# Moving the square root of the final layer norm from the scalar engine to the GPSIMD engine, with an exponent operand and a scalar-engine step in the last block

A Trainium2 kernel in raw Bass, reviewed for correctness before it was run.

## The reference

~~~python
import numpy as np
import jax
import jax.numpy as jnp
def _softmax(x, axis=-1):
    return jax.nn.softmax(x, axis=axis)
def _gelu(x):
    return jax.nn.gelu(x, approximate=True)
def _silu(x):
    return jax.nn.silu(x)
def _sigmoid(x):
    return jax.nn.sigmoid(x)
def _layernorm(x, axis=-1, eps=1e-05):
    m = jnp.mean(x, axis=axis, keepdims=True)
    v = jnp.var(x, axis=axis, keepdims=True)
    return (x - m) / jnp.sqrt(v + eps)
def _scatter_add(tgt, idx, src, axis=0):
    return tgt.at[idx].add(src)
def _segment_sum(src, seg, n):
    return jax.ops.segment_sum(src, seg, n)
kernel_name = 'mk_gnn_resnorm_d2_gnn_r32_fb142f'
def setup_inputs(seed: int=0):
    np.random.seed(seed)
    _w = jnp.asarray
    def _rec_inputs():
        import jax
        import jax.numpy as jnp
        _gk = jax.random.key(seed)
        x = -0.0009044 + 1 * jax.random.normal(jax.random.fold_in(_gk, 1), (3125, 160), jnp.float32)
        src = jax.random.randint(jax.random.fold_in(_gk, 2), (100000,), 0, 3125, jnp.int32)
        dst = jax.random.randint(jax.random.fold_in(_gk, 3), (100000,), 0, 3125, jnp.int32)
        _o = jnp.argsort(dst, stable=True)
        src = src[_o]
        dst = dst[_o]
        edge_attr_3 = 0.00047201 + 1.00023 * jax.random.normal(jax.random.fold_in(_gk, 12), (100000, 3), jnp.float32)
        edge_attr_4 = -0.000149047 + 1.00006 * jax.random.normal(jax.random.fold_in(_gk, 13), (100000, 4), jnp.float32)
        edge_attr_64 = 0.000279952 + 1.00013 * jax.random.normal(jax.random.fold_in(_gk, 14), (100000, 64), jnp.float32)
        edge_attr_8 = 0.000735704 + 1.0001 * jax.random.normal(jax.random.fold_in(_gk, 15), (100000, 8), jnp.float32)
        node_vec1 = jax.random.uniform(jax.random.fold_in(_gk, 17), (3125, 1), jnp.float32, 0.0, 1)
        return (x, src, dst, edge_attr_3, edge_attr_4, edge_attr_64, edge_attr_8, node_vec1)
    x, src, dst, edge_attr_3, edge_attr_4, edge_attr_64, edge_attr_8, node_vec1 = _rec_inputs()
    def _L0_gnn_setup():
        import jax, jax.numpy as jnp
        import numpy as np
        N_NODES = 10000
        N_EDGES = 10000
        NUM_NEIGHBORS = 32.0
        INV_SQRT3 = 1.0 / np.sqrt(3.0)
        def _fctp_scalar_attr(xs, xv, Ws, Wv, a):
            out_s = xs @ Ws * (a / np.sqrt(xs.shape[1]))[:, None]
            out_v = jnp.einsum('nuc,uw->nwc', xv, Wv) * (a / np.sqrt(xv.shape[1]))[:, None, None]
            return (out_s, out_v)
        key = jax.random.key(seed)
        ks = jax.random.split(key, 16)
        f32 = jnp.float32
        return {'node_input': jax.random.normal(ks[0], (N_NODES, 160), f32), 'node_attr': jnp.ones((N_NODES, 1), f32), 'edge_attr': jax.random.normal(ks[1], (N_EDGES, 4), f32), 'edge_scalar_attr': jax.random.normal(ks[2], (N_EDGES, 8), f32), 'Wsc0': jax.random.normal(ks[3], (64, 64), f32), 'Wsc1': jax.random.normal(ks[4], (32, 32), f32), 'Wl1_0': jax.random.normal(ks[5], (64, 64), f32), 'Wl1_1': jax.random.normal(ks[6], (32, 32), f32), 'Wfc1': jax.random.normal(ks[7], (8, 64), f32), 'Wfc2': jax.random.normal(ks[8], (64, 64), f32), 'Wfc3': jax.random.normal(ks[9], (64, 192), f32), 'Wl2_s': jax.random.normal(ks[10], (96, 64), f32), 'Wl2_v': jax.random.normal(ks[11], (96, 32), f32), 'Wa': jax.random.normal(ks[12], (96, 1), f32), 'edge_src': jax.random.randint(ks[13], (N_EDGES,), 0, N_NODES), 'edge_dst': jax.random.randint(ks[14], (N_EDGES,), 0, N_NODES)}
    _L0_gnn_all = _L0_gnn_setup()
    _L0_gnn_in = {k: v for k, v in _L0_gnn_all.items() if k in ('Wsc0', 'Wsc1', 'Wl1_0', 'Wl1_1', 'Wfc1', 'Wfc2', 'Wfc3', 'Wl2_s', 'Wl2_v', 'Wa')}
    del _L0_gnn_all
    def _L1_gnn_setup():
        import jax, jax.numpy as jnp
        import numpy as np
        N_NODES = 10000
        N_EDGES = 10000
        MUL0, MUL1 = (64, 32)
        EDGE_DIM = 64
        W_NUMEL = 224
        DENOM = 32.0
        SQRT3 = 3.0 ** 0.5
        INV_SQRT3 = 1.0 / SQRT3
        INV_SQRT2 = 2.0 ** (-0.5)
        def _forward(node_feature, edge_attr, edge_feature, W_skip0, W_skip1, W_nl0, W_nl1, W_fc1, W_fc2, W_out_s, W_out_v, edge_index):
            N = node_feature.shape[0]
            E = edge_attr.shape[0]
            s = node_feature[:, :MUL0]
            v = node_feature[:, MUL0:].reshape(N, MUL1, 3)
            skip_s = s @ W_skip0
            skip_v = jnp.einsum('nmi,mk->nki', v, W_skip1)
            s = s @ W_nl0
            v = jnp.einsum('nmi,mk->nki', v, W_nl1)
            rhat = edge_attr / jnp.linalg.norm(edge_attr, axis=-1, keepdims=True)
            sh1 = SQRT3 * rhat
            w = jax.nn.relu(edge_feature @ W_fc1) @ W_fc2
            w0, w1, w2, w3, w4 = jnp.split(w, [64, 128, 160, 192], axis=-1)
            src, dst = (edge_index[0], edge_index[1])
            xs = s[dst]
            xv = v[dst]
            out0a = w0 * xs
            out0b = w3 * (jnp.einsum('emi,ei->em', xv, sh1) * INV_SQRT3)
            out1a = (w1 * xs)[:, :, None] * sh1[:, None, :]
            out1b = w2[:, :, None] * xv
            out1c = w4[:, :, None] * (jnp.cross(xv, sh1[:, None, :]) * INV_SQRT2)
            tp = jnp.concatenate([out0a, out0b, out1a.reshape(E, -1), out1b.reshape(E, -1), out1c.reshape(E, -1)], axis=-1)
            agg = jax.ops.segment_sum(tp, src, num_segments=N) / DENOM
            agg_s = agg[:, :96]
            agg_v = agg[:, 96:].reshape(N, 128, 3)
            out_s = agg_s @ W_out_s + skip_s
            out_v = jnp.einsum('nmi,mk->nki', agg_v, W_out_v) + skip_v
            fs = jax.nn.silu(out_s[:, :MUL0])
            gate = jax.nn.sigmoid(out_s[:, MUL0:MUL0 + 32])
            gv = gate[:, :, None] * out_v
            return jnp.concatenate([fs, gv.reshape(N, -1)], axis=-1)
        key = jax.random.key(seed)
        ks = jax.random.split(key, 12)
        def lin(k, fi, fo):
            return jax.random.normal(k, (fi, fo), jnp.float32) / np.float32(np.sqrt(fi))
        return {'node_feature': jax.random.normal(ks[0], (N_NODES, MUL0 + 3 * MUL1), jnp.float32), 'edge_attr': jax.random.normal(ks[1], (N_EDGES, 3), jnp.float32), 'edge_feature': jax.random.normal(ks[2], (N_EDGES, EDGE_DIM), jnp.float32), 'W_skip0': lin(ks[3], MUL0, 96), 'W_skip1': lin(ks[4], MUL1, 32), 'W_nl0': lin(ks[5], MUL0, MUL0), 'W_nl1': lin(ks[6], MUL1, MUL1), 'W_fc1': lin(ks[7], EDGE_DIM, 64), 'W_fc2': lin(ks[8], 64, W_NUMEL), 'W_out_s': lin(ks[9], 96, 96), 'W_out_v': lin(ks[10], 128, 32), 'edge_index': jax.random.randint(ks[11], (2, N_EDGES), 0, N_NODES)}
    _L1_gnn_all = _L1_gnn_setup()
    _L1_gnn_in = {k: v for k, v in _L1_gnn_all.items() if k in ('W_skip0', 'W_skip1', 'W_nl0', 'W_nl1', 'W_fc1', 'W_fc2', 'W_out_s', 'W_out_v')}
    del _L1_gnn_all
    return {'x': x, 'src': src, 'dst': dst, 'edge_attr_3': edge_attr_3, 'edge_attr_4': edge_attr_4, 'edge_attr_64': edge_attr_64, 'edge_attr_8': edge_attr_8, 'node_vec1': node_vec1, 'L0_gnn_Wsc0': _L0_gnn_in['Wsc0'], 'L0_gnn_Wsc1': _L0_gnn_in['Wsc1'], 'L0_gnn_Wl1_0': _L0_gnn_in['Wl1_0'], 'L0_gnn_Wl1_1': _L0_gnn_in['Wl1_1'], 'L0_gnn_Wfc1': _L0_gnn_in['Wfc1'], 'L0_gnn_Wfc2': _L0_gnn_in['Wfc2'], 'L0_gnn_Wfc3': _L0_gnn_in['Wfc3'], 'L0_gnn_Wl2_s': _L0_gnn_in['Wl2_s'], 'L0_gnn_Wl2_v': _L0_gnn_in['Wl2_v'], 'L0_gnn_Wa': _L0_gnn_in['Wa'], 'L1_gnn_W_skip0': _L1_gnn_in['W_skip0'], 'L1_gnn_W_skip1': _L1_gnn_in['W_skip1'], 'L1_gnn_W_nl0': _L1_gnn_in['W_nl0'], 'L1_gnn_W_nl1': _L1_gnn_in['W_nl1'], 'L1_gnn_W_fc1': _L1_gnn_in['W_fc1'], 'L1_gnn_W_fc2': _L1_gnn_in['W_fc2'], 'L1_gnn_W_out_s': _L1_gnn_in['W_out_s'], 'L1_gnn_W_out_v': _L1_gnn_in['W_out_v']}
def reference(x, src, dst, edge_attr_3, edge_attr_4, edge_attr_64, edge_attr_8, node_vec1, L0_gnn_Wsc0, L0_gnn_Wsc1, L0_gnn_Wl1_0, L0_gnn_Wl1_1, L0_gnn_Wfc1, L0_gnn_Wfc2, L0_gnn_Wfc3, L0_gnn_Wl2_s, L0_gnn_Wl2_v, L0_gnn_Wa, L1_gnn_W_skip0, L1_gnn_W_skip1, L1_gnn_W_nl0, L1_gnn_W_nl1, L1_gnn_W_fc1, L1_gnn_W_fc2, L1_gnn_W_out_s, L1_gnn_W_out_v):
    import jax
    import jax.numpy as jnp
    def _L0_gnn_ref(node_input, node_attr, edge_attr, edge_scalar_attr, Wsc0, Wsc1, Wl1_0, Wl1_1, Wfc1, Wfc2, Wfc3, Wl2_s, Wl2_v, Wa, edge_src, edge_dst):
        import jax, jax.numpy as jnp
        import numpy as np
        N_NODES = 10000
        N_EDGES = 10000
        NUM_NEIGHBORS = 32.0
        INV_SQRT3 = 1.0 / np.sqrt(3.0)
        def _fctp_scalar_attr(xs, xv, Ws, Wv, a):
            out_s = xs @ Ws * (a / np.sqrt(xs.shape[1]))[:, None]
            out_v = jnp.einsum('nuc,uw->nwc', xv, Wv) * (a / np.sqrt(xv.shape[1]))[:, None, None]
            return (out_s, out_v)
        N = node_input.shape[0]
        a = node_attr[:, 0]
        xs = node_input[:, :64]
        xv = node_input[:, 64:].reshape(N, 32, 3)
        sc_s, sc_v = _fctp_scalar_attr(xs, xv, Wsc0, Wsc1, a)
        f_s, f_v = _fctp_scalar_attr(xs, xv, Wl1_0, Wl1_1, a)
        h = jax.nn.gelu(edge_scalar_attr @ Wfc1 / np.sqrt(8.0))
        h = jax.nn.gelu(h @ Wfc2 / np.sqrt(64.0))
        w = h @ Wfc3 / np.sqrt(64.0)
        w0, w1, w2, w3 = (w[:, :64], w[:, 64:128], w[:, 128:160], w[:, 160:192])
        gs = f_s[edge_src]
        gv = f_v[edge_src]
        y0 = edge_attr[:, 0]
        y1 = edge_attr[:, 1:4]
        mid0 = w0 * gs * y0[:, None]
        mid1 = w3 * jnp.einsum('euc,ec->eu', gv, y1) * INV_SQRT3
        mid2 = (w1 * gs)[:, :, None] * y1[:, None, :]
        mid3 = w2[:, :, None] * gv * y0[:, None, None]
        inv = 1.0 / np.sqrt(NUM_NEIGHBORS)
        seg = lambda x: jax.ops.segment_sum(x, edge_dst, num_segments=N) * inv
        ns0, ns1, nv2, nv3 = (seg(mid0), seg(mid1), seg(mid2), seg(mid3))
        mid_s = jnp.concatenate([ns0, ns1], axis=1)
        mid_v = jnp.concatenate([nv2, nv3], axis=1)
        out_s = mid_s @ Wl2_s * (a / np.sqrt(96.0))[:, None]
        out_v = jnp.einsum('nuc,uw->nwc', mid_v, Wl2_v) * (a / np.sqrt(96.0))[:, None, None]
        alpha = mid_s @ Wa * (a / np.sqrt(96.0))[:, None]
        res_s = sc_s + alpha * out_s
        res_v = sc_v + alpha[:, :, None] * out_v
        return jnp.concatenate([res_s, res_v.reshape(N, 96)], axis=1)
    def _L1_gnn_ref(node_feature, edge_attr, edge_feature, W_skip0, W_skip1, W_nl0, W_nl1, W_fc1, W_fc2, W_out_s, W_out_v, edge_index):
        import jax, jax.numpy as jnp
        import numpy as np
        N_NODES = 10000
        N_EDGES = 10000
        MUL0, MUL1 = (64, 32)
        EDGE_DIM = 64
        W_NUMEL = 224
        DENOM = 32.0
        SQRT3 = 3.0 ** 0.5
        INV_SQRT3 = 1.0 / SQRT3
        INV_SQRT2 = 2.0 ** (-0.5)
        def _forward(node_feature, edge_attr, edge_feature, W_skip0, W_skip1, W_nl0, W_nl1, W_fc1, W_fc2, W_out_s, W_out_v, edge_index):
            N = node_feature.shape[0]
            E = edge_attr.shape[0]
            s = node_feature[:, :MUL0]
            v = node_feature[:, MUL0:].reshape(N, MUL1, 3)
            skip_s = s @ W_skip0
            skip_v = jnp.einsum('nmi,mk->nki', v, W_skip1)
            s = s @ W_nl0
            v = jnp.einsum('nmi,mk->nki', v, W_nl1)
            rhat = edge_attr / jnp.linalg.norm(edge_attr, axis=-1, keepdims=True)
            sh1 = SQRT3 * rhat
            w = jax.nn.relu(edge_feature @ W_fc1) @ W_fc2
            w0, w1, w2, w3, w4 = jnp.split(w, [64, 128, 160, 192], axis=-1)
            src, dst = (edge_index[0], edge_index[1])
            xs = s[dst]
            xv = v[dst]
            out0a = w0 * xs
            out0b = w3 * (jnp.einsum('emi,ei->em', xv, sh1) * INV_SQRT3)
            out1a = (w1 * xs)[:, :, None] * sh1[:, None, :]
            out1b = w2[:, :, None] * xv
            out1c = w4[:, :, None] * (jnp.cross(xv, sh1[:, None, :]) * INV_SQRT2)
            tp = jnp.concatenate([out0a, out0b, out1a.reshape(E, -1), out1b.reshape(E, -1), out1c.reshape(E, -1)], axis=-1)
            agg = jax.ops.segment_sum(tp, src, num_segments=N) / DENOM
            agg_s = agg[:, :96]
            agg_v = agg[:, 96:].reshape(N, 128, 3)
            out_s = agg_s @ W_out_s + skip_s
            out_v = jnp.einsum('nmi,mk->nki', agg_v, W_out_v) + skip_v
            fs = jax.nn.silu(out_s[:, :MUL0])
            gate = jax.nn.sigmoid(out_s[:, MUL0:MUL0 + 32])
            gv = gate[:, :, None] * out_v
            return jnp.concatenate([fs, gv.reshape(N, -1)], axis=-1)
        return _forward(node_feature, edge_attr, edge_feature, W_skip0, W_skip1, W_nl0, W_nl1, W_fc1, W_fc2, W_out_s, W_out_v, edge_index)
    edge_index = jnp.stack([src, dst])
    x = _layernorm(x + _L0_gnn_ref(x, node_vec1, edge_attr_4, edge_attr_8, L0_gnn_Wsc0, L0_gnn_Wsc1, L0_gnn_Wl1_0, L0_gnn_Wl1_1, L0_gnn_Wfc1, L0_gnn_Wfc2, L0_gnn_Wfc3, L0_gnn_Wl2_s, L0_gnn_Wl2_v, L0_gnn_Wa, src, dst), axis=-1)
    x = _layernorm(x + _L1_gnn_ref(x, edge_attr_3, edge_attr_64, L1_gnn_W_skip0, L1_gnn_W_skip1, L1_gnn_W_nl0, L1_gnn_W_nl1, L1_gnn_W_fc1, L1_gnn_W_fc2, L1_gnn_W_out_s, L1_gnn_W_out_v, edge_index), axis=-1)
    return x
_drawn_inputs = setup_inputs
def setup_inputs(seed=0):
    import zlib
    import numpy as np
    out = dict(_drawn_inputs(seed))
    spreads = {}
    factors = {'edge_attr_4': 2.896,
     'edge_attr_8': 3.07,
     'L0_gnn_Wl1_0': 3.248,
     'L0_gnn_Wl1_1': 3.579,
     'L0_gnn_Wfc1': 3.228,
     'L0_gnn_Wfc2': 3.04,
     'L0_gnn_Wfc3': 3.045,
     'L0_gnn_Wl2_s': 4.572,
     'L0_gnn_Wl2_v': 3.779,
     'L0_gnn_Wa': 2.672}
    for name, (base, spread) in spreads.items():
        noise = np.random.default_rng([zlib.crc32(name.encode()), seed]).standard_normal(out[name].shape)
        drawn = base * np.exp(spread * noise) if base else spread * noise
        out[name] = jnp.asarray(drawn.astype(out[name].dtype))
    for name, factor in factors.items():
        out[name] = (out[name] * factor).astype(out[name].dtype)
    return out
~~~

## The kernel before

This version passed the check below.

Parts that the change does not touch are left out, as marked.

~~~python
from contextlib import ExitStack
import concourse.bass as bass
from concourse import mybir
from concourse.alu_op_type import AluOpType as ALU
F32 = mybir.dt.float32
I32 = mybir.dt.int32
ACT = mybir.ActivationFunctionType
AX = mybir.AxisListType
N, E = 3125, 100000
FT = 5
P = 128
NT = -(-N // P)
NP = NT * P
NC = NT // FT
assert NT % FT == 0
S, V = 64, 32
D = S + 3 * V
G = 4
NGRP = -(-E // (P * G))
NGRP += NGRP % 2
TILES = NGRP * G
EP = TILES * P
GE = G * P
WIN = 24
SWEEP = -(-(N + 1) // WIN)
ACCW = max(NP, N + WIN, SWEEP * WIN)
NTAB = 4
ZROWS = -(-(N + P) // (NGRP // 2))
TROWS = NGRP // 2 * ZROWS
OW = 96 + 96
GW = S + 5 * V
W8 = 8
FW = 288
LW = OW + 1
ROW_PARTS = (range(0, 4), range(4, 7))
ROOT_AT = 10
CHUNK = (0, 32, 160)
WF2_PARTS = ((0, 0, 160, 32), (0, 32, 0, 64), (1, 0, 64, 96), (1, 96, 192, 32),
             (2, 0, 128, 32), (2, 32, 192, 32), (2, 64, 128, 32), (2, 96, 192, 32))
RP = 112
RT = TILES // RP
assert RP * RT == TILES
NPAIR = TILES // 2
EPS = 1e-5
# ... lines 45 to 66 left out
def gnn_kernel(nc, t, out):
    top = ExitStack()
    with top:
        def sb(ctx, name, shape, dt=F32):
            return ctx.enter_context(nc.sbuf_tensor(name, shape, dt))
        def pb(ctx, name, shape, dt=F32):
            return ctx.enter_context(nc.psum_tensor(name, shape, dt))
        def sem(ctx, name):
            return ctx.enter_context(nc.semaphore(name))
# ... lines 76 to 92 left out
        rstd = sb(top, "rstd", [P, NT])
        ntmp = sb(top, "ntmp", [P, 2, NT])
        wf1 = sb(top, "wf1", [P, P])
        wf2 = sb(top, "wf2", [P, 3, P])
# ... lines 97 to 109 left out
        with ExitStack() as c1:
# ... lines 111 to 204 left out
            def _(act):
# ... lines 206 to 208 left out
                act.wait_ge(wn_in, 16 * 8)
                act.activation(w_s2[:, :, :], w_s[:, :, :], ACT.Copy, scale=1.0 / 8.0).then_inc(wn_scaled, 1)
                act.activation(w_v2[:, :, :], w_v[:, :, :], ACT.Copy, scale=float(V) ** -0.5).then_inc(wn_scaled, 1)
                act.wait_ge(a_in, 16)
                for u in range(NT):
                    m, at = divmod(u, FT)
                    if u in (ROOT_AT, ROOT_AT + 9):
                        h = int(u > ROOT_AT)
                        act.wait_ge(dsq_done, h + 1)
                        act.activation(dirn[:, 1, 0:len(ROW_PARTS[h]), :], dirn[:, 0, 0:len(ROW_PARTS[h]), :],
                                       ACT.Sqrt).then_inc(droot_done, 1)
                    act.wait_ge(n_ready, u + 1)
                    if at == 0 and m >= 2:
                        act.wait_ge(f_out[m % 2], 16 * (m // 2))
                    act.activation(frow[:, m % 2, at, :], ps_n[u % 2][:, 0:D], ACT.Copy,
                                   scale=a_col[:, u:u + 1]).then_inc(f_ready, 1)
                    if at == FT - 1:
                        act.wait_ge(f_ready, u + 1)
# ... lines 227 to 313 left out
        with ExitStack() as cs:
# ... lines 315 to 419 left out
            def _(sp):
# ... lines 421 to 479 left out
                for u in range(NT):
# ... lines 481 to 484 left out
                    if at == FT - 1:
                        sp.dma_start(tile_rows(t["tabs"][0], m), skrow[:, m % 2, :, :]).then_inc(y_out[m % 2], 16)
                sp.wait_ge(y_out[0], 16 * (-(-NC // 2)))
                sp.wait_ge(y_out[1], 16 * (NC // 2))
                for r in range(3):
                    sp.wait_ge(feat_out[r], 16 * len(range(r, NT, 3)))
# ... lines 491 to 585 left out
            def _(act):
                act.wait_ge(w_in, 16 * 6)
                act.activation(w3[:, :], w3raw[:, :], ACT.Copy, scale=1.0 / 8.0).then_inc(w3_ok, 1)
                def gelus(u, j, r):
                    act.wait_ge(h1_ready, u + 1)
                    since(act, h2_ready, u - 1)
                    act.activation(h1[:, r % 2, :], ps_h1[:, :], ACT.Gelu_apprx_tanh,
                                   scale=8.0 ** -0.5).then_inc(g1_done, 1)
                    act.wait_ge(h2_ready, u + 1)
                    since(act, w_ready, u - 1)
                    act.activation(h2[:, r % 2, :], ps_h2[:, :], ACT.Gelu_apprx_tanh,
                                   scale=1.0 / 8.0).then_inc(g2_done, 1)
                    if r % 4 == 0 and runs(u + 4, NGRP):
                        since(act, prod_done, u - 8)
# ... lines 600 to 605 left out
                inv = 3072.0 ** -0.5
                act.activation(r_s[0:S, 0, :], r_raw[0:S, 0, 0:65], ACT.Copy, scale=inv).then_inc(r_ok, 1)
                act.activation(r_s[0:96, 1, :], r_raw[0:96, 1, 0:65], ACT.Copy, scale=inv * 3.0 ** -0.5).then_inc(r_ok, 1)
                for c in range(3):
                    act.activation(r_v[S:P, 1 + c, V * c:V * c + V], r_raw[S:P, 3, 0:V], ACT.Copy, scale=inv).then_inc(r_ok, 1)
                act.activation(r_v[0:96, 0, :], r_raw[0:96, 2, :], ACT.Copy, scale=inv).then_inc(r_ok, 1)
                act.wait_ge(r_ok, 6)
                act.drain().then_inc(joined, 1)
                act.wait_ge(joined, 5 * 1)
                def out_rows(u):
# ... lines 616 to 620 left out
                    act.activation(skrow[:, m % 2, at, :], ps_y[u % 2][:, D:D + OW], ACT.Copy).then_inc(y_done, 1)
                for m in range(NC):
                    cols = slice(m * FT * P, (m + 1) * FT * P)
                    for c in range(1, 3):
                        q = slice(V * c, V * c + V)
                        act.activation(acc_c[q, 0, cols], acc_c[q, c, cols], ACT.Copy).then_inc(diag_done, 1)
                for m in range(NC):
                    if m == 1:
                        act.wait_ge(sq_done, 1)
                        act.activation(nrm[:, 1, :], nrm[:, 0, :], ACT.Sqrt).then_inc(root_done, 1)
                    tiles = slice(m * FT, (m + 1) * FT)
                    act.wait_ge(ln_var, m + 1)
                    act.activation(ntmp[:, 0, tiles], ntmp[:, 1, tiles], ACT.Sqrt).then_inc(ln_root, 1)
                    for u in range(m * FT, (m + 1) * FT):
                        act.wait_ge(tr_done, u + 1)
# ... lines 636 to 642 left out
                inv = 1.0 / 32.0
                act.activation(ro_s[0:V, :], ro_raw[0:V, 0, :], ACT.Copy, scale=inv * 3.0 ** -0.5).then_inc(ro_ok, 1)
                act.activation(ro_s[V:S, :], ro_raw[V:S, 0, :], ACT.Copy, scale=inv).then_inc(ro_ok, 1)
                act.activation(ro_s[S:P, :], ro_raw[S:P, 0, :], ACT.Copy, scale=inv).then_inc(ro_ok, 1)
                for k in range(2):
                    for q in range(4):
                        cross = q == 3 or (k == 1 and q == 1)
                        act.activation(ro_v[V * q:V * q + V, k, :], ro_raw[V * q:V * q + V, 1 + k, :], ACT.Copy,
                                       scale=inv * (2.0 ** -0.5 if cross else 1.0)).then_inc(ro_ok, 1)
                act.wait_ge(ro_ok, 11)
                act.drain().then_inc(joined, 1)
# ... lines 654 to 688 left out
            def _(pe):
# ... lines 690 to 734 left out
                def nodes():
# ... lines 736 to 750 left out
                    def project(u):
# ... lines 752 to 757 left out
                        pe.matmul(ps_y[r][:, D + 96:D + OW], xt2_v[:, r, :], wn_v[:, 1, :], start=True,
                                  stop=True).then_inc(y_ready, 1)
                    for m in range(NC + 1):
                        if m < NC:
                            pe.wait_ge(diag_done, 2 * (m + 1))
                            for u in range(m * FT, (m + 1) * FT):
# ... lines 764 to 855 left out
            def _(dve):
# ... lines 857 to 906 left out
                            select(u, r % 2, dcur[:, :], u * SWEEP + n + 1)
                            dve.wait_ge(agg_done, u * SWEEP + n + 1)
                            add_window(r % 2, n * WIN)
                            dve.tensor_scalar(dcur[:, :], dcur[:, :], float(-WIN), None, ALU.add).then_inc(cur_done, 1)
                    steps(dve, NGRP, step, 4, 4)
                def nodes():
                    done = [0]
                    def link(ins):
                        done[0] += 1
                        ins.then_inc(ch, 1)
                        dve.wait_ge(ch, done[0])
                    dve.wait_ge(pidx_ok, 1)
                    link(dve.tensor_scalar(pad_off[:, :], src_f[:, :], -1.0, pidx[:, :], ALU.mult, ALU.add))
                    def updated(u):
                        here, ps = xres[:, u, :], ps_r[u % 3]
                        dve.wait_ge(r_ready, u + 1)
                        dve.tensor_tensor(alpha[:, u:u + 1], ps[:, S:S + 1], a2_col[:, u:u + 1], ALU.mult).then_inc(al_done, 1)
                        dve.wait_ge(al_done, u + 1)
                        dve.scalar_tensor_tensor(here[:, 0:S], ps[:, 0:S], alpha[:, u:u + 1], here[:, 0:S],
                                                 ALU.mult, ALU.add)
                        dve.scalar_tensor_tensor(here[:, S:D], ps[:, 65:161], alpha[:, u:u + 1], here[:, S:D],
                                                 ALU.mult, ALU.add).then_inc(xp_done, 1)
                        dve.wait_ge(xp_done, u + 1)
                        dve.bn_stats(bst[:, u, :], here).then_inc(bs_done, 1)
                    def squares():
                        dve.wait_ge(attr_in, 16)
                        link(dve.tensor_tensor(nrm[:, 0, :], sh[:, :, 0], sh[:, :, 0], ALU.mult))
                        link(dve.tensor_tensor(nrm[:, 1, :], sh[:, :, 1], sh[:, :, 1], ALU.mult))
                        link(dve.tensor_tensor(nrm[:, 0, :], nrm[:, 0, :], nrm[:, 1, :], ALU.add))
                        link(dve.tensor_tensor(nrm[:, 1, :], sh[:, :, 2], sh[:, :, 2], ALU.mult))
                        dve.tensor_tensor(nrm[:, 0, :], nrm[:, 0, :], nrm[:, 1, :], ALU.add).then_inc(sq_done, 1)
                    def inverse():
                        dve.wait_ge(root_done, 1)
                        link(dve.reciprocal(rel_f[:, :], nrm[:, 1, :]))
                    def newton():
                        link(dve.tensor_tensor(nrm[:, 1, :], rel_f[:, :], rel_f[:, :], ALU.mult))
                        link(dve.tensor_tensor(nrm[:, 1, :], nrm[:, 1, :], nrm[:, 0, :], ALU.mult))
                        link(dve.tensor_scalar(nrm[:, 1, :], nrm[:, 1, :], -0.5 * 3.0 ** 0.5, 1.5 * 3.0 ** 0.5, ALU.mult, ALU.add))
                        link(dve.tensor_tensor(rel_f[:, :], rel_f[:, :], nrm[:, 1, :], ALU.mult))
                    def directions():
                        link(dve.tensor_tensor(sh[:, :, :], sh[:, :, :],
                                               rel_f[:, :].unsqueeze(2).to_broadcast([P, TILES, 3]), ALU.mult))
                    parts = (squares, inverse, newton, directions)
                    for m in range(NC):
                        chunk = range(m * FT, (m + 1) * FT)
                        for u in chunk:
                            updated(u)
                        for u in chunk:
                            dve.wait_ge(bs_done, u + 1)
                            dve.bn_aggr(mv[:, u, :], bst[:, u, :]).then_inc(mv_done, 1)
                        dve.wait_ge(mv_done, (m + 1) * FT)
                        layer_norm_scale(dve, link, mv, ntmp, rstd, ln_var, ln_root, slice(m * FT, (m + 1) * FT), m + 1)
                        for u in chunk:
                            dve.tensor_scalar(xres[:, u, :], xres[:, u, :], mv[:, u, 0:1], rstd[:, u:u + 1],
                                              ALU.subtract, ALU.mult).then_inc(x1_done, 1)
                        if m < len(parts):
                            parts[m]()
                def second_layer(sweep):
                    def window_hot(g, r, turn):
                        dve.wait_ge(hot_in[r], 32 * (turn + 1))
                        since(dve, x_ready, g - 1)
                        dve.scalar_tensor_tensor(hot[:, r, :], dst_bc[:, r, :], slot_f[:, bass.ds(g, 1)], dir_bc[:, r, :],
                                                 ALU.is_equal, ALU.mult).then_inc(hot4_done, 1)
                    def equal(g, r, turn):
                        dve.wait_ge(sb_in[r], 16 * (turn + 1))
                        since(dve, d_ready, 2 * (g - 1))
                        dve.tensor_tensor(same[:, r, :, :], src_bc[:, r, :, :],
                                          src_f[:, bass.ds(g * G, G)].unsqueeze(2).to_broadcast([P, G, P]),
                                          ALU.is_equal).then_inc(same_done, 1)
                    def products(u, j, r):
                        dve.wait_ge(w4_ready, u + 1)
                        dve.wait_ge(relu_done, j * 2 + r // 2 + 1)
                        since(dve, o_ready, u - 1)
                        dve.tensor_tensor(prod[:, r % 2, :, :, :].rearrange("p k c e -> p k (c e)"),
                                          ps_w4[:, :, 0:3 * P], xg[:, r // 2, r % 2 * 2:r % 2 * 2 + 2, :],
                                          ALU.mult).then_inc(feat_done, 1)
                    def finish(u, r):
                        dve.wait_ge(os_done, u + 1)
                        dve.tensor_tensor(ash[:, :, :, :], ps_o[:, :, 96:128].unsqueeze(2).to_broadcast([P, 2, 3, V]),
                                          sh[:, bass.ds(u * 2, 2), :].unsqueeze(3).to_broadcast([P, 2, 3, V]),
                                          ALU.mult).then_inc(ash_done, 1)
                        dve.wait_ge(ash_done, u + 1)
                        dve.tensor_tensor(msg[:, r % 2, :, 96:OW], ps_o[:, :, 128:224],
                                          ash[:, :, :, :].rearrange("p k c u -> p k (c u)"), ALU.add).then_inc(ov_done, 1)
                    def target(u, r):
                        two = bass.ds(u * 2, 2)
                        dve.wait_ge(sum_done, u + 1)
                        dve.scalar_tensor_tensor(moved[:, r % 2, :], summed[:, r, :, OW:LW].squeeze(2), rank2,
                                                 pad_off[:, two], ALU.is_gt, ALU.mult).then_inc(moved_done, 1)
                        dve.wait_ge(moved_done, u + 1)
                        dve.tensor_tensor(sidx[:, r, :], moved[:, r % 2, :], src_f[:, two], ALU.add).then_inc(sidx_done, 1)
                    def step(s, j, r):
                        if sweep and r % 2 == 0:
                            if runs(j * 2 + r // 2 + 1, NGRP):
                                sweep(j * 2 + r // 2 + 1)
                        if runs(s, NPAIR):
                            products(s, j, r)
                            if r % 2 == 0:
                                if runs(j * 2 + r // 2 + 2, NGRP):
                                    window_hot(j * 2 + r // 2 + 2, r // 2, j + 1)
                                equal(j * 2 + r // 2, r // 2, j)
                        u, _, ur = lagged(s, j, r, 1, 4)
                        if runs(u, NPAIR):
                            finish(u, ur)
                        u, _, ur = lagged(s, j, r, 3, 4)
                        if runs(u, NPAIR):
                            target(u, ur)
                    rank1, rank2 = rank_i[:, 0:1].bitcast(F32), rank_i[:, 1:2].bitcast(F32)
                    for r in range(2):
                        for k in range(2):
                            dve.tensor_copy(msg[:, r, k, OW:LW], rank1).then_inc(rank_set, 1)
                    dve.wait_ge(rank_set, 4)
                    window_hot(0, 0, 0)
                    window_hot(1, 1, 0)
                    if sweep:
                        dve.memset(gfeat[:, :, :], 0.0).then_inc(lane_set, 1)
                        dve.wait_ge(lane_ok4, 1)
                        dve.wait_ge(lane_set, 1)
                        sweep(0)
                    split_steps(dve, NPAIR, 3, step, 4, short=4)
                def sweep(g):
                    for k in range(G):
                        q = g * G + k
                        settled(dve, gfeat_done, q, passed)
                        dve.memset(gacc[:, :], 0.0)
                        dve.tensor_copy(gsh[:, :], sh[:, bass.ds(q, 1), :].squeeze(1))
                        dve.tensor_copy(gcur[:, :], dst_f[:, bass.ds(q, 1)]).then_inc(gcur_done, 1)
                        with dve.Fori(0, NT) as b:
                            settled(dve, gcur_done, q * (NT + 1) + b + 1, passed_g)
                            dve.tensor_scalar(goh[:, :], lane[:, :], gcur[:, 0:1], None, ALU.is_equal).then_inc(goh_done, 1)
                            settled(dve, gt_ready, q * NT + b + 1, passed_g)
                            dve.tensor_copy(goht[:, :], ps_x4[:, 2, 3 * P:4 * P]).then_inc(goht_done, 1)
                            settled(dve, gx_ready, q * NT + b + 1, passed_g)
                            dve.tensor_tensor(gacc[:, :], gacc[:, :], ps_x4[:, 3, 0:D], ALU.add)
                            dve.tensor_scalar(gcur[:, :], gcur[:, :], float(-P), None, ALU.add).then_inc(gcur_done, 1)
                        settled(dve, gcur_done, (q + 1) * (NT + 1), passed)
                        v = [gacc[:, S + V * c:S + V * c + V] for c in range(3)]
                        y = [gsh[:, c:c + 1] for c in range(3)]
                        at_v = (gfeat[:, 1, S:96], gfeat[:, 2, 0:32], gfeat[:, 2, S:96])
                        at_x = (gfeat[:, 1, 96:P], gfeat[:, 2, 32:S], gfeat[:, 2, 96:P])
                        dve.tensor_copy(gfeat[:, 0, V:96], gacc[:, 0:S])
                        dve.tensor_copy(gfeat[:, 1, 0:S], gacc[:, 0:S])
                        for c in range(3):
                            dve.tensor_copy(at_v[c], v[c])
                            dve.tensor_scalar(gtmp[:, c, :], v[(c + 2) % 3], y[(c + 1) % 3], None, ALU.mult)
                        dve.tensor_scalar(gtmp[:, 3, :], v[0], y[0], None, ALU.mult).then_inc(gstep, 1)
                        settled(dve, gstep, q * 2 + 1, passed)
                        for c in range(3):
                            dve.scalar_tensor_tensor(at_x[c], v[(c + 1) % 3], y[(c + 2) % 3], gtmp[:, c, :],
                                                     ALU.mult, ALU.subtract)
                        dve.scalar_tensor_tensor(gacc[:, 0:V], v[1], y[1], gtmp[:, 3, :], ALU.mult, ALU.add).then_inc(gstep, 1)
                        settled(dve, gstep, q * 2 + 2, passed)
                        dve.scalar_tensor_tensor(gfeat[:, 0, 0:V], v[2], y[2], gacc[:, 0:V],
                                                 ALU.mult, ALU.add).then_inc(gfeat_done, 1)
                def join(k):
                    dve.drain().then_inc(joined, 1)
                    dve.wait_ge(joined, 5 * k)
                ok = dve.value_load(win_ok[0:1, 0:1], min_val=0, max_val=1)
                with dve.If(ok):
                    fast()
                    join(1)
                    nodes()
                    join(2)
                    second_layer(None)
                with dve.Else():
                    general()
                    join(1)
                    nodes()
                    join(2)
                    second_layer(sweep)
        c4.close()
        with ExitStack() as c5:
            tabs = sb(c5, "tabs", [P, NC, NTAB, FT, OW])
            tsum = sb(c5, "tsum", [P, 2, 2, FT, OW])
            so = sb(c5, "so", [P, 2, FT, OW])
            sg = sb(c5, "sg", [P, 2, FT, 96])
            upd = sb(c5, "upd", [P, 2, FT, D])
            bst5 = sb(c5, "bst5", [P, NT, 6])
            orow = sb(c5, "orow", [P, NC, FT, D])
            tin = [sem(c5, f"tin{i}") for i in range(NC)]
            half_done, half2_done, so_done, sg_done, upd_done, res_done, bs5, mv5 = (
                sem(c5, n) for n in ("half_done", "half2_done", "so_done", "sg_done", "upd_done", "res_done", "bs5", "mv5"))
            lv5, lr5, on_done, ch5, o_out = sem(c5, "lv5"), sem(c5, "lr5"), sem(c5, "on_done"), sem(c5, "ch5"), sem(c5, "o_out")
            block = c5.enter_context(nc.Block())
            @block.sync
            def _(sp):
                for m in range(NC):
                    for k in range(2):
                        sp.dma_start(tabs[:, m, k, :, :], tile_rows(t["tabs"][k], m)).then_inc(tin[m], 16)
                for m in range(NC):
                    sp.wait_ge(on_done, m + 1)
                    sp.dma_start(tile_rows(out, m), orow[:, m, :, :]).then_inc(o_out, 16)
                sp.wait_ge(o_out, 16 * NC)
            @block.gpsimd
            def _(pool):
                for m in range(NC):
                    pool.wait_ge(tin[m], 16 * NTAB)
                    since(pool, so_done, m - 1)
                    pool.tensor_tensor(tsum[:, m % 2, 1, :, :], tabs[:, m, 2, :, :], tabs[:, m, 3, :, :],
                                       ALU.add).then_inc(half2_done, 1)
            @block.scalar
            def _(act):
                for m in range(NC):
                    for k in range(2, NTAB):
                        act.dma_start(tabs[:, m, k, :, :], tile_rows(t["tabs"][k], m)).then_inc(tin[m], 16)
                for m in range(NC):
                    act.wait_ge(so_done, m + 1)
                    since(act, upd_done, m - 1)
                    act.activation(sg[:, m % 2, :, :], so[:, m % 2, :, 0:96], ACT.Sigmoid).then_inc(sg_done, 1)
                act.wait_ge(lv5, 1)
                act.activation(ntmp[:, 0, :], ntmp[:, 1, :], ACT.Sqrt).then_inc(lr5, 1)
            @block.vector
            def _(dve):
                done = [0]
                def link(ins):
                    done[0] += 1
                    ins.then_inc(ch5, 1)
                    dve.wait_ge(ch5, done[0])
                def sums(m):
                    r = m % 2
                    dve.wait_ge(tin[m], 16 * NTAB)
                    dve.tensor_tensor(tsum[:, r, 0, :, :], tabs[:, m, 0, :, :], tabs[:, m, 1, :, :], ALU.add).then_inc(half_done, 1)
                    dve.wait_ge(half_done, m + 1)
                    dve.wait_ge(half2_done, m + 1)
                    dve.tensor_tensor(so[:, r, :, :], tsum[:, r, 0, :, :], tsum[:, r, 1, :, :], ALU.add).then_inc(so_done, 1)
                def update(m):
                    r = m % 2
                    dve.wait_ge(sg_done, m + 1)
                    dve.tensor_tensor(upd[:, r, :, 0:S], so[:, r, :, 0:S], sg[:, r, :, 0:S], ALU.mult)
                    dve.tensor_tensor(upd[:, r, :, S:D].rearrange("p a (c u) -> p a c u", c=3),
                                      so[:, r, :, 96:OW].rearrange("p a (c u) -> p a c u", c=3),
                                      sg[:, r, :, S:96].unsqueeze(2).to_broadcast([P, FT, 3, V]), ALU.mult).then_inc(upd_done, 1)
                    dve.wait_ge(upd_done, m + 1)
                    here = xres[:, m * FT:(m + 1) * FT, :]
                    dve.tensor_tensor(here, here, upd[:, r, :, :], ALU.add).then_inc(res_done, 1)
                    dve.wait_ge(res_done, m + 1)
                    for u in range(m * FT, (m + 1) * FT):
                        dve.bn_stats(bst5[:, u, :], xres[:, u, :]).then_inc(bs5, 1)
                    for u in range(m * FT, (m + 1) * FT):
                        dve.wait_ge(bs5, u + 1)
                        dve.bn_aggr(mv[:, u, :], bst5[:, u, :]).then_inc(mv5, 1)
                for m in range(NC + 1):
                    if m < NC:
                        sums(m)
                    if m:
                        update(m - 1)
                dve.wait_ge(mv5, NT)
                layer_norm_scale(dve, link, mv, ntmp, rstd, lv5, lr5, slice(0, NT), 1)
                for u in range(NT):
                    m, at = divmod(u, FT)
                    mean, scale = mv[:, u, 0:1], rstd[:, u:u + 1]
                    dve.tensor_scalar(orow[:, m, at, 0:S], xres[:, u, 0:S], mean, scale, ALU.subtract, ALU.mult)
                    last = dve.tensor_scalar(orow[:, m, at, S:D].rearrange("p (u c) -> p c u", c=3),
                                             xres[:, u, S:D].rearrange("p (c u) -> p c u", c=3), mean, scale,
                                             ALU.subtract, ALU.mult)
                    if at == FT - 1:
                        last.then_inc(on_done, 1)
def layer_norm_scale(dve, link, mv, ntmp, rstd, var_ready, root_ready, tiles, turn):
    root, var, scale = ntmp[:, 0, tiles], ntmp[:, 1, tiles], rstd[:, tiles]
    dve.tensor_scalar(var, mv[:, tiles, 1], EPS, None, ALU.add).then_inc(var_ready, 1)
    dve.wait_ge(root_ready, turn)
    link(dve.reciprocal(scale, root))
    link(dve.tensor_tensor(root, scale, scale, ALU.mult))
    link(dve.tensor_tensor(root, root, var, ALU.mult))
    link(dve.tensor_scalar(root, root, -0.5, 1.5, ALU.mult, ALU.add))
    link(dve.tensor_tensor(scale, scale, root, ALU.mult))
def split_steps(eng, units, lag, body, unroll=2, short=0):
    first = -(-(lag + 2) // unroll) * unroll
    last = max(first, (units - short) // unroll * unroll)
    for s in range(first):
        body(s, s // unroll, s % unroll)
    if last > first:
        with eng.Fori(first // unroll, last // unroll) as j:
            for r in range(unroll):
                body(j * unroll + r, j, r)
    for s in range(last, units + lag):
        body(s, s // unroll, s % unroll)
def kernel(**inputs):
    import numpy as np
    import concourse.bacc as bacc
    from concourse.bass_utils import run_bass_kernel_spmd
    nc = bacc.Bacc("TRN2", target_bir_lowering=False, num_devices=1)
    arr = {k: np.asarray(v) for k, v in inputs.items()}
    def pad(a, n, value):
        full = np.full((n,) + a.shape[1:], value, a.dtype)
        full[:a.shape[0]] = a
        return full
    def cols(a):
        return np.ascontiguousarray(a.reshape(-1, P, *a.shape[1:]).swapaxes(0, 1))
    x = pad(arr["x"], NP, 0)
    x = np.concatenate([x[:, :S], x[:, S:].reshape(NP, V, 3).transpose(0, 2, 1).reshape(NP, 3 * V)], 1)
    src, dst = pad(arr["src"], EP, N), pad(arr["dst"], EP, N)
    ea8, ea64 = pad(arr["edge_attr_8"], EP, 0), pad(arr["edge_attr_64"], EP, 0)
    data = {
        "x_rows": cols(x), "xt": np.ascontiguousarray(x.T),
        "a_col": cols(pad(arr["node_vec1"][:, 0], NP, 0)),
        "src_col": cols(src), "dst_col": cols(dst), "src_rows": src.reshape(NGRP, GE),
        "dst_rows": dst.reshape(NGRP, G, P), "tile_first": np.ascontiguousarray(dst[::P]).reshape(1, TILES),
        "slot_first": np.ascontiguousarray(dst[::P].reshape(NGRP, G).T),
        "ea3_rows": np.ascontiguousarray(pad(arr["edge_attr_3"], EP, 1).reshape(TILES, P, 3).transpose(0, 2, 1)),
        "dst_first": np.ascontiguousarray(dst[::GE]).reshape(1, NGRP),
        "ea3": cols(pad(arr["edge_attr_3"], EP, 1)), "ea4": cols(pad(arr["edge_attr_4"], EP, 0)),
        "ea8": np.ascontiguousarray(ea8.reshape(NGRP, 2, 256, 8).transpose(1, 3, 0, 2)).reshape(16, NGRP * 256),
        "ea64": np.ascontiguousarray(ea64.reshape(NGRP, 2, 2, P, 64).transpose(0, 2, 4, 1, 3)).reshape(NGRP, P, 256),
    }
    for name in arr:
        if name.startswith(("L0_gnn_W", "L1_gnn_W")):
            data[name] = arr[name]
    arrays, t = {}, {}
    for name, a in data.items():
        arrays["in_" + name] = np.ascontiguousarray(a)
        t[name] = nc.dram_tensor("in_" + name, a.shape, mybir.dt.from_np(a.dtype), kind="ExternalInput").ap()
    def scratch(name, shape):
        return nc.dram_tensor(name, shape, F32, kind="Internal").ap()
    t["f0"] = scratch("f0", (NP, D))
    t["feat"] = scratch("feat", (NP, 4 * FW))
    t["sh_rows"] = scratch("sh_rows", (TILES, 4, P))
    t["hot_dst"] = nc.dram_tensor("hot_dst", (NGRP, P, P), I32, kind="Internal").ap()
    t["hot_dir"] = scratch("hot_dir", (NGRP, P, P))
    t["tabs"] = [scratch(f"tab{i}", (TROWS, OW)) for i in range(NTAB)]
    out = nc.dram_tensor("out", (NP, D), F32, kind="ExternalOutput").ap()
    gnn_kernel(nc, t, out)
    r = run_bass_kernel_spmd(nc, [arrays], core_ids=[0])
    return r.results[0]["out"][:N]
~~~

## The change

The final layer norm needs the square root of the variance before its reciprocal and Newton step. The change computes it on GPSIMD as `var ** 0.5` with a `tensor_tensor` using `ALU.pow`, so ScalarE no longer needs the Sqrt table after the Sigmoids. The 0.5 exponents are placed in a column of the existing statistics tile `bst5` instead of a new buffer, and `half2_done` carries the readiness of that column. ScalarE keeps an affine pass over the variance into another column of `bst5`.

~~~diff
--- before.py
+++ after.py
@@ -1103,8 +1103,12 @@
                     pool.wait_ge(tin[m], 16 * NTAB)
                     since(pool, so_done, m - 1)
                     pool.tensor_tensor(tsum[:, m % 2, 1, :, :], tabs[:, m, 2, :, :], tabs[:, m, 3, :, :],
                                        ALU.add).then_inc(half2_done, 1)
+                pool.memset(bst5[:, :, 1], 0.5).then_inc(half2_done, 1)
+                pool.wait_ge(lv5, 1)
+                pool.wait_ge(half2_done, NC+1)
+                pool.tensor_tensor(ntmp[:, 0, :], ntmp[:, 1, :], bst5[:, :, 1], ALU.pow).then_inc(lr5, 1)
             @block.scalar
             def _(act):
                 for m in range(NC):
                     for k in range(2, NTAB):
@@ -1113,9 +1117,9 @@
                     act.wait_ge(so_done, m + 1)
                     since(act, upd_done, m - 1)
                     act.activation(sg[:, m % 2, :, :], so[:, m % 2, :, 0:96], ACT.Sigmoid).then_inc(sg_done, 1)
                 act.wait_ge(lv5, 1)
-                act.activation(ntmp[:, 0, :], ntmp[:, 1, :], ACT.Sqrt).then_inc(lr5, 1)
+                act.activation(bst5[:, :, 0], ntmp[:, 1, :], ACT.Identity, scale=ntmp[:,1,0:1], bias=ntmp[:, 1, 1:2])
             @block.vector
             def _(dve):
                 done = [0]
                 def link(ins):
~~~

## The check

The check is the build for the chip, then a run in the instruction-level simulator with its race detector on. The run must end, and the outputs must be finite and agree with the reference within bounds. The ways it can end:

A. it passes
B. a data race: two accesses to the same memory (SBUF, PSUM or DRAM) that nothing orders, a PSUM bank conflict among them
C. a semaphore race: a wait that different increments can meet, or an increment or clear that is not ordered with a wait and can change what the wait sees
D. deadlock or hang: instructions wait on each other for ever, whether the build finds the cycle, the simulator stops, or the run times out
E. NaN or inf turns up in an output or on the way
F. wrong values: finite, but they differ from the reference by more than the check allows
G. a read of memory that was never written or still holds another tile's data, or an access out of bounds
H. the build refuses the kernel: no space, an operand or instruction that the hardware rules do not allow, or a check of the builder such as low-precision accumulation
I. the chip stops the program with an error

## The review, before the run

The edit touches `bst5`, `ntmp` and the semaphores `half2_done`, `lv5` and `lr5`, all in the last block. NT = 25, FT = 5 and NC = 5.

**`bst5`, column 1 (riskiest).** `bst5` is `[P, NT, 6]` and is not spare. VectorE writes all six entries of each row with `dve.bn_stats(bst5[:, u, :], xres[:, u, :])` and reads them with `dve.bn_aggr(mv[:, u, :], bst5[:, u, :])`. The new `pool.memset(bst5[:, :, 1], 0.5)` writes entry 1 of all 25 rows.

The memset has no wait of its own. It follows the Pool loop, whose last waits are `pool.wait_ge(tin[m], 16 * NTAB)` and `since(pool, so_done, m - 1)` at m = 4. Taking `since` as a wait for that count, which its buffer use implies, Pool knows only that `so_done` has reached 3, so `sums(2)` is finished.

VectorE's order is sums 0, sums 1, update 0, sums 2, update 1, sums 3, update 2, sums 4, update 3, update 4. At best, update 0 lies before the memset. Updates 1 to 4, which write and read rows 5 to 24, are unordered with it.

In the other direction, no VectorE wait before those updates covers the memset. `dve.wait_ge(half2_done, m + 1)` asks for at most 5, and the memset makes the sixth increment. This leaves unordered write/write pairs with `bn_stats` and write/read pairs with `bn_aggr`.

The wait on `lv5` comes after the memset, so it orders only the `pow`. `pool.wait_ge(half2_done, NC+1)` orders Pool with its own memset and says nothing about VectorE.

**Values behind the race.** If the memset lands early, `bn_stats` for later chunks replaces 0.5 with a statistic and `pow` uses that as its exponent. If it lands between a row's `bn_stats` and `bn_aggr`, the mean and variance are corrupted. The exponents are right only if the memset falls after every `bn_aggr`, and nothing forces that. One Newton step cannot repair a wrong root. Without a race detector this would most likely end as wrong values.

**`bst5`, column 0.** ScalarE writes `bst5[:, :, 0]` after `act.wait_ge(lv5, 1)`. VectorE raises `lv5` after `dve.wait_ge(mv5, NT)`, so every `bn_aggr` is complete. Pool reads column 1 at that time, and the bytes are disjoint. The result is never read.

**`ntmp`.** Row 1 is written by the `tensor_scalar` that increments `lv5`. Pool and ScalarE read it after waiting on `lv5`, and it is not written again. Row 0 is written by the `pow`, which increments `lr5`. VectorE waits on that before `reciprocal(scale, root)`. Safe.

**Semaphore counts.** `half2_done` receives 5 + 1 increments, all from Pool, against waits of 1 to 5 on VectorE and 6 on Pool. `lr5` still gets one increment for one wait. `lv5` has two waiters at 1 and is not cleared. No wait is left without its increment, and there is no cycle: the `pow` needs `lv5`, which does not depend on `lr5`.

**`tsum`, `so`, `sg`, `upd`.** Their code and waits are unchanged.

**Shapes and legality.** All three `pow` operands are `[P, 25]` fp32 in SBUF, so GPSIMD touches no PSUM. The `[P, 1]` scale follows a form already used with `a_col`, and Identity takes the bias. Whether the builder takes `pow` on this engine is not shown in the visible code, which leaves a small chance of refusal.

**Numerics.** The variance plus EPS is positive, so a correct `** 0.5` is finite and the Newton step would absorb small error.

The place that deserves the least trust is the memset of `bst5[:, :, 1]` while VectorE is still using that tile for statistics.

Chances: A 2%, B 86%, C 2%, D 1%, E 1%, F 4%, G 1%, H 3%, I 0%.

Forecast: B

## The result

The version failed with a data race.

~~~text
RaceCondition: Single-core race (core 0)
WRITE(bst5) without proper synchronization with prior op READ(bst5) which is DVE instruction #4214, but this WRITE is only synchronized with DVE instructions through #4205.
Prior Instruction I-9334 : DVE BNStatsAggregate wait:S[bs5]>=6 out=[dt.float32@mv_set+10:[[50, 128], [1, 2]]] in=[dt.float32@bst5_set+30:[[150, 128], [1, 6]]]  update:S[mv5]++1
Current Instruction I-9253 :  PL Memset out=[dt.float32@bst5_set+1:[[150, 128], [6, 25]]] mode=Const constant=1056964608  update:S[half2_done]++1
~~~

## The repair

A later version passed the same check. Against the failing version:

~~~diff
--- before.py
+++ after.py
@@ -1098,33 +1098,33 @@
                     sp.dma_start(tile_rows(out, m), orow[:, m, :, :]).then_inc(o_out, 16)
                 sp.wait_ge(o_out, 16 * NC)
             @block.gpsimd
             def _(pool):
                 for m in range(NC):
                     pool.wait_ge(tin[m], 16 * NTAB)
                     since(pool, so_done, m - 1)
                     pool.tensor_tensor(tsum[:, m % 2, 1, :, :], tabs[:, m, 2, :, :], tabs[:, m, 3, :, :],
                                        ALU.add).then_inc(half2_done, 1)
-                pool.memset(bst5[:, :, 1], 0.5).then_inc(half2_done, 1)
+                pool.memset(a2_col[:, :], 0.5).then_inc(half2_done, 1)
                 pool.wait_ge(lv5, 1)
                 pool.wait_ge(half2_done, NC+1)
-                pool.tensor_tensor(ntmp[:, 0, :], ntmp[:, 1, :], bst5[:, :, 1], ALU.pow).then_inc(lr5, 1)
+                pool.tensor_tensor(ntmp[:, 0, :], ntmp[:, 1, :], a2_col[:, :], ALU.pow).then_inc(lr5, 1)
             @block.scalar
             def _(act):
                 for m in range(NC):
                     for k in range(2, NTAB):
                         act.dma_start(tabs[:, m, k, :, :], tile_rows(t["tabs"][k], m)).then_inc(tin[m], 16)
                 for m in range(NC):
                     act.wait_ge(so_done, m + 1)
                     since(act, upd_done, m - 1)
                     act.activation(sg[:, m % 2, :, :], so[:, m % 2, :, 0:96], ACT.Sigmoid).then_inc(sg_done, 1)
                 act.wait_ge(lv5, 1)
-                act.activation(bst5[:, :, 0], ntmp[:, 1, :], ACT.Identity, scale=ntmp[:,1,0:1], bias=ntmp[:, 1, 1:2])
+                act.activation(tsum[:, 0, 0, 0, 0:25], ntmp[:, 1, :], ACT.Identity, scale=ntmp[:,1,0:1], bias=ntmp[:, 1, 1:2])
             @block.vector
             def _(dve):
                 done = [0]
                 def link(ins):
                     done[0] += 1
                     ins.then_inc(ch5, 1)
                     dve.wait_ge(ch5, done[0])
                 def sums(m):
                     r = m % 2
~~~

## Which parts matter

Each of these was run through the same check:

- only the part of the repair at lines 1107 to 1110 (from `pool.memset(bst5[:, :, 1], 0.5).then_inc(half2_done, 1)`) of the failing version: passed the check
- only the part of the repair at lines 1121 to 1121 (from `act.activation(bst5[:, :, 0], ntmp[:, 1, :], ACT.Identity, scale=ntmp[`) of the failing version: failed with a data race, as before

## Why

**The fault.** `bst5` is VectorE's working tile for the last layer norm. In `update(m)` VectorE fills all six entries of each row with `dve.bn_stats(bst5[:, u, :], xres[:, u, :])`. It then reads them with `dve.bn_aggr(mv[:, u, :], bst5[:, u, :])`.

The change makes Pool write entry 1 of all 25 rows with `pool.memset(bst5[:, :, 1], 0.5)`. That memset has no wait of its own. Within this block it inherits only what Pool waited for in its loop.

The last such wait on VectorE is `since(pool, so_done, m - 1)` at m = 4. It covers three increments of `so_done`, so everything up to the second add of `sums(2)`.

**The message, counted out.**
- The read waits for `S[bs5]>=6`. In the code this is `dve.wait_ge(bs5, u + 1)`, so u = 5.
- The input offset 30 is row 5 times six entries. The output offset 10 is `mv` row 5 times two.
- Row 5 is the first row of `update(1)`, which runs straight after `sums(2)`.
- Between the `so` add of `sums(2)` and that `bn_aggr` come two `upd` multiplies, the `here` add and five `bn_stats`. The `bn_aggr` is therefore the ninth instruction after the `so` add.
- The tool reports synchronisation through #4205 and the conflicting read at #4214, which are nine apart. This fits #4205 being the `so` add, if waits carry no number of their own.
- The write at `bst5_set+1` with pattern `[6, 25]` is entry 1 of every row. The constant 1056964608 is the bit pattern of 0.5.

So a Pool write and a VectorE read touch entry 1 of row 5, and nothing orders them. The `bn_stats` writes and `bn_aggr` reads of rows 5 to 24 all lack the same order. The tool names one pair only.

The two waits after the memset cannot help. `pool.wait_ge(lv5, 1)` orders the `pow`, because `lv5` follows `dve.wait_ge(mv5, NT)`. `pool.wait_ge(half2_done, NC+1)` orders Pool with its own memset.

**The repair.** The part that decides is the one at lines 1107 to 1110. It puts the exponents in `a2_col` and reads them from there in the `pow`. Run alone, it passed.

It cures the fault rather than hiding it, because Pool no longer writes into the statistics tile at all. The memset still has no wait, but no line of the last block other than that memset and the `pow` uses `a2_col`.

Its reader in the printed code is `a2_col[:, u:u + 1]` in `updated(u)`, inside `nodes()`. That call is followed by `join(2)`, where VectorE drains and waits for `joined` to reach `5 * k`. Pool's side of that join is in left-out lines, as is the fill of `a2_col`. The passing run supports the order.

The part at line 1121 moves ScalarE's output from `bst5[:, :, 0]` to a piece of `tsum`. Run alone, it failed with a data race as before. It has nothing to do with the fault: that write follows `act.wait_ge(lv5, 1)`, when every `bn_aggr` is done.

Keeping column 1 and moving the memset below `pool.wait_ge(lv5, 1)` should also order the accesses. This is not run.

**Not settled.** The message does not show why the read of row 5 is named rather than the earlier `bn_stats` write to that row. It also gives no output values for the failing version.

## On a chip

It can do harm on a chip, because the Trainium skill's architecture page says that engines run in parallel and are ordered only by semaphores, and calls unsynchronised access to the same memory a real hazard. By the code, a `bn_stats` after the memset replaces 0.5 with a statistic that `pow` then uses as its exponent, and a memset between a row's `bn_stats` and `bn_aggr` corrupts that row's mean and variance. No chip run is shown.

## The review in hindsight

The review named the cause and the letter. The deciding step was to ask what Pool knows of VectorE when the memset issues: "Pool knows only that `so_done` has reached 3, so `sums(2)` is finished." Setting that beside VectorE's order of `sums` and `update` put the first unordered row in `update(1)`. That is where the tool's row 5 lies.

It also separated the two waits placed after the memset from the memset itself, and cleared ScalarE's write to column 0 through `lv5`. The runs of the single parts agree with both. Its doubt whether the builder takes `pow` on GPSIMD was closed by the passing version, which keeps that instruction.

One sentence is too strict: "The exponents are right only if the memset falls after every `bn_aggr`". For the exponents alone it is enough to fall after each row's last `bn_stats`. Falling between a row's `bn_stats` and its `bn_aggr` harms the mean and variance, as the review itself says a sentence earlier. The forecast does not depend on this.

## What to carry to other kernels

When a change borrows part of an existing tile as scratch, list every access to that tile, those of the writing engine included. For each one meant to come first, find the wait before the new write that covers it, and for each one meant to come later, the wait before that access that covers the write. A wait placed after the write protects only what follows it, and a wait by the writing engine on its own increment says nothing about other engines. A column that looks free may belong to an instruction that writes or reads the whole row, as `bn_stats` and `bn_aggr` do here.
